# A change to a kernel

A Trainium2 kernel in Tile for eight cores. Each change is traced through the code before it is run; then its result is given, and at the end why.

## The reference

~~~python
import numpy as np
import jax
import jax.numpy as jnp
def _softmax(x, axis=-1):
    return jax.nn.softmax(x, axis=axis)
def _gelu(x):
    return jax.nn.gelu(x, approximate=True)
def _silu(x):
    return jax.nn.silu(x)
def _sigmoid(x):
    return jax.nn.sigmoid(x)
def _layernorm(x, axis=-1, eps=1e-05):
    m = jnp.mean(x, axis=axis, keepdims=True)
    v = jnp.var(x, axis=axis, keepdims=True)
    return (x - m) / jnp.sqrt(v + eps)
def _scatter_add(tgt, idx, src, axis=0):
    return tgt.at[idx].add(src)
def _segment_sum(src, seg, n):
    return jax.ops.segment_sum(src, seg, n)
kernel_name = 'mk_seq_postln_d1_jaxref_r2_810fc7'
def setup_float32(seed: int=0):
    np.random.seed(seed)
    _w = jnp.asarray
    def _L0_attn_setup():
        import jax, jax.numpy as jnp
        import numpy as np
        NUM_HEADS = 16
        key = jax.random.key(0)
        kx, kq, kk, kv = jax.random.split(key, 4)
        N, S, D = (2, 2048, 512)
        scale = 1.0 / np.sqrt(D)
        x = jax.random.normal(kx, (N, S, D), dtype=jnp.float32)
        Wq = jax.random.normal(kq, (D, D), dtype=jnp.float32) * scale
        Wk = jax.random.normal(kk, (D, D), dtype=jnp.float32) * scale
        Wv = jax.random.normal(kv, (D, D), dtype=jnp.float32) * scale
        return {'x': x, 'Wq': Wq, 'Wk': Wk, 'Wv': Wv}
    _L0_attn_in = _L0_attn_setup()
    def _L0_ffn_setup():
        import jax, jax.numpy as jnp
        import numpy as np
        MAX_VAL = 100.0
        key = jax.random.key(0)
        k1, k2, k3 = jax.random.split(key, 3)
        B, S, D_IN, D_OUT = (4, 4096, 512, 512)
        x = jax.random.normal(k1, (B, S, D_IN), dtype=jnp.float32)
        weights = jax.random.normal(k2, (D_OUT, D_IN), dtype=jnp.float32)
        scale = jnp.ones((D_OUT,), dtype=jnp.float32)
        bias = jax.random.normal(k3, (D_OUT,), dtype=jnp.float32)
        return {'x': x, 'weights': weights, 'scale': scale, 'bias': bias}
    _L0_ffn_in = _L0_ffn_setup()
    _d = {'L0_attn_x': _L0_attn_in['x'], 'L0_attn_Wq': _L0_attn_in['Wq'], 'L0_attn_Wk': _L0_attn_in['Wk'], 'L0_attn_Wv': _L0_attn_in['Wv'], 'L0_ffn_weights': _L0_ffn_in['weights'], 'L0_ffn_scale': _L0_ffn_in['scale'], 'L0_ffn_bias': _L0_ffn_in['bias']}
    _x0 = _d['L0_attn_x']
    _d['L0_attn_x'] = jax.random.normal(jax.random.fold_in(jax.random.key(0), 1), (4, 2048, 512), dtype=_x0.dtype)
    del _x0
    return _d
def reference_float32(L0_attn_x, L0_attn_Wq, L0_attn_Wk, L0_attn_Wv, L0_ffn_weights, L0_ffn_scale, L0_ffn_bias):
    def _L0_attn_ref(x, Wq, Wk, Wv):
        import jax, jax.numpy as jnp
        import numpy as np
        NUM_HEADS = 16
        N, S, D = x.shape
        H = NUM_HEADS
        hd = D // H
        q = (x @ Wq.T).reshape(N, S, H, hd).transpose(0, 2, 1, 3)
        k = (x @ Wk.T).reshape(N, S, H, hd).transpose(0, 2, 1, 3)
        v = (x @ Wv.T).reshape(N, S, H, hd).transpose(0, 2, 1, 3)
        energy = jnp.einsum('nhqd,nhkd->nhqk', q, k)
        attn = jax.nn.softmax(energy / jnp.sqrt(jnp.float32(hd)), axis=3)
        out = jnp.einsum('nhql,nhld->nhqd', attn, v)
        return out.transpose(0, 2, 1, 3).reshape(N, S, D)
    def _L0_ffn_ref(x, weights, scale, bias):
        import jax, jax.numpy as jnp
        import numpy as np
        MAX_VAL = 100.0
        w = (weights >= 0.0).astype(x.dtype) * 2.0 - 1.0
        y = jnp.einsum('bsi,oi->bso', x, w)
        y = y * scale + bias
        y = jnp.clip(y, -MAX_VAL, MAX_VAL)
        return y
    x = L0_attn_x
    x = _layernorm(x + _L0_attn_ref(x, L0_attn_Wq, L0_attn_Wk, L0_attn_Wv), axis=-1)
    x = _layernorm(x + _L0_ffn_ref(x, L0_ffn_weights, L0_ffn_scale, L0_ffn_bias), axis=-1)
    return x
_drawn_inputs = setup_float32
def setup_float32(seed=0):
    import zlib
    import numpy as np
    out = dict(_drawn_inputs(seed))
    spreads = {'L0_ffn_scale': (1.0, 0.2)}
    factors = {}
    for name, (base, spread) in spreads.items():
        noise = np.random.default_rng([zlib.crc32(name.encode()), seed]).standard_normal(out[name].shape)
        drawn = base * np.exp(spread * noise) if base else spread * noise
        out[name] = jnp.asarray(drawn.astype(out[name].dtype))
    for name, factor in factors.items():
        out[name] = (out[name] * factor).astype(out[name].dtype)
    return out
def setup_inputs():
    return {k: jnp.asarray(v).astype(jnp.bfloat16) for k, v in setup_float32(0).items()}
def reference(**inputs):
    out = reference_float32(**{k: v.astype(jnp.float32) for k, v in inputs.items()})
    return jax.tree.map(lambda v: v.astype(jnp.bfloat16), out)
~~~

## The kernel

This version passes the check below. Parts that the changes do not touch are left out, as marked.

~~~python
# ... lines 1 to 9 stand in the diff
    nc = tc.nc
    bf = mybir.dt.bfloat16
    f32 = mybir.dt.float32
    ACT = mybir.ActivationFunctionType
    ALU = mybir.AluOpType
    ET = mybir.EngineType
    PSUM = bass.MemoryType.PSUM
    x = ins["L0_attn_x"]
    Wq, Wk, Wv = ins["L0_attn_Wq"], ins["L0_attn_Wk"], ins["L0_attn_Wv"]
    Wf, fs, fb = ins["L0_ffn_weights"], ins["L0_ffn_scale"], ins["L0_ffn_bias"]
    out = outs[0]
    out_rows = out[:, :, :].rearrange("n s d -> (n s) d").rearrange("(r t p) d -> t p r d", r=8, p=128)
    of = out[:, :, :].rearrange("n s d -> (n s) d")
    scale = 1.0 / (32.0 ** 0.5)
    xf = x[:, :, :].rearrange("n s d -> (n s) d")
    pid = nc.sync.partition_id()
    own = nc.sync.snap(pid * 1024)
    oth = nc.sync.snap((pid // 2) * 2048 + ((pid + 1) % 2) * 1024)
    import contextlib
    with contextlib.ExitStack() as es:
# ... lines 30 to 37 stand in the diff
        WfT = const.tile([128, 4, 512], bf, name="WfT")
        xTs = [const.tile([128, 8, 512], bf, name=f"xT{j}") for j in range(2)]
        xT = [xTs[j // 2][:, 4 * (j % 2):4 * (j % 2) + 4, :] for j in range(4)]
        KT = const.tile([128, 4, 2048], bf, name="KT")
        QT = const.tile([128, 4, 1024], bf, name="QT")
# ... lines 43 to 49 stand in the diff
        ident = const.tile([128, 128], bf, name="ident")
        sel = const.tile([128, 4], bf, name="sel")
        ones = const.tile([128, 32], bf, name="ones")
        rall = const.tile([128, 128], f32, name="rall")
        mhalf = const.tile([128, 4], f32, name="mhalf")
        epst = const.tile([128, 1], f32, name="epst")
        nc.scalar.preload_act_table_set("natural_log_exp_and_others")
        nc.sync.dma_start(out=w0[0], in_=Wk[0:128, :])
        nc.sync.dma_start(out=w0[1], in_=Wq[0:128, :])
        nc.sync.dma_start(out=xr[:, 0:4, :], in_=xf[bass.ds(own, 512), :].rearrange("(t p) d -> p t d", p=128))
        nc.sync.dma_start(out=w0[2], in_=Wv[0:128, :])
        def load_wT(dst, src, r0, r1):
            for c in range(4):
                nc.sync.dma_start_transpose(dst[:, c, r0:r1], src[r0:r1, c * 128:(c + 1) * 128])
        def load_xT(ck):
            base = own if ck < 2 else oth
            for c in range(4):
                nc.sync.dma_start_transpose(xT[ck][:, c, :],
                                            xf[bass.ds(base + (ck % 2) * 512, 512), c * 128:(c + 1) * 128])
# ... lines 69 to 75 left out
        nc.sync.dma_start(out=xr[:, 4:8, :], in_=xf[bass.ds(own + 512, 512), :].rearrange("(t p) d -> p t d", p=128))
        warm = const.tile([128, 256], bf, name="warm")
        nc.vector.memset(warm[:], 0.0)
        nc.gpsimd.memset(ident[:], 0.0)
        nc.gpsimd.affine_select(out=ident[:], in_=ident[:], compare_op=ALU.not_equal, fill=1.0,
# ... lines 81 to 84 left out
        nc.gpsimd.memset(sel[:], 0.0)
        nc.gpsimd.affine_select(out=sel[:], in_=sel[:], compare_op=ALU.not_equal, fill=1.0,
# ... lines 87 to 93 left out
        def later(fn):
            late.append(fn)
        def run_late():
            while late:
                late.pop(0)()
        late2 = []
        def later2(fn):
            late2.append(fn)
        def run_late2():
            run_late()
            while late2:
                late2.pop(0)()
        def misc(shape=(128, 512)):
            run_late()
            return psO.tile(list(shape), f32, name="misc", tag="misc")
        def proj_K(g, ck, ps=None):
            p = ps if ps is not None else misc()
            for c in range(4):
                nc.tensor.matmul(p[:, :], lhsT=WkT[:, c, g * 128:(g + 1) * 128], rhs=xT[ck][:, c, :],
                                 start=(c == 0), stop=(c == 3))
            later(lambda: nc.vector.tensor_copy(KT[:, g, ck * 512:(ck + 1) * 512], p[:, :]))
        def proj_Q(g, j, act=False, ps=None):
            p = ps if ps is not None else misc()
            for c in range(4):
                nc.tensor.matmul(p[:, :], lhsT=WqT[:, c, g * 128:(g + 1) * 128], rhs=xT[j][:, c, :],
                                 start=(c == 0), stop=(c == 3))
            if act:
                nc.scalar.copy(QT[:, g, j * 512:(j + 1) * 512], p[:, :])
            else:
                later(lambda: nc.vector.tensor_copy(QT[:, g, j * 512:(j + 1) * 512], p[:, :]))
        def proj_V(g, ck):
            p = misc((128, 4, 128))
            for i in range(4):
                for c in range(4):
                    nc.tensor.matmul(p[:, i, :], lhsT=xT[ck][:, c, i * 128:(i + 1) * 128],
                                     rhs=WvT[:, c, g * 128:(g + 1) * 128],
                                     start=(c == 0), stop=(c == 3), skip_group_check=True)
            later(lambda: nc.vector.tensor_copy(V[:, ck * 4:(ck + 1) * 4, g * 128:(g + 1) * 128], p[:]))
        def prep_ffn(c):
            t = work.tile([128, 512], bf, name="wsgn", tag="wsgn")
            nc.vector.tensor_scalar(t[:], WfT[:, c, :], scalar1=0.0, scalar2=2.0, op0=ALU.is_ge, op1=ALU.mult)
            nc.vector.scalar_tensor_tensor(WfT[:, c, :], t[:], -1.0, scb[:], op0=ALU.add, op1=ALU.mult)
        units = []
        ustart = []
        for bi, (g, q0, qn) in enumerate(BLOCKS):
            m = 512 // qn
            ustart.append(len(units))
            for kg in range(16 // m):
                for h in range(4):
                    units.append((bi, g, kg, h, q0, qn, m))
        ustart.append(len(units))
# ... lines 145 to 162 stand in the diff
                for u in range(s, e):
                    bi, g, kg, h, q0, qn, m = units[u]
                    if k >= m:
                        continue
                    kt = kg * m + k
                    nc.tensor.matmul(t[:, u - s, k * qn:(k + 1) * qn],
                                     lhsT=KT[32 * h:32 * h + 32, g, kt * 128:(kt + 1) * 128],
                                     rhs=QT[32 * h:32 * h + 32, g, q0:q0 + qn],
# ... lines 171 to 177 stand in the diff
                nc.scalar.activation(ring[:, a % RING:a % RING + (b - a), :], t[:, a - s:b - s, :], ACT.Exp, scale=scale)
                a = b
        def emit_PV(s, e):
# ... lines 181 to 188 stand in the diff
                    bi, g, kg, h, q0, qn, m = units[u]
                    if k >= m:
                        continue
                    kt = kg * m + k
                    pv = pvt[bi][0]
                    nc.tensor.matmul(pv[32 * h:32 * h + 32, 0:qn],
                                     lhsT=V[:, kt, g * 128 + h * 32:g * 128 + h * 32 + 32],
                                     rhs=ring[:, u % RING, k * qn:(k + 1) * qn],
                                     start=(kt == 0), stop=(kt == 15), skip_group_check=True)
        def emit_add(o):
            bi, g, kg, h, q0, qn, m = units[o * 8]
            r0 = (o * 8) % RING
            if o * 8 + 8 == n_units:
                return None
            pa = work.tile([128, 2048], bf, name="pa", tag="pa", bufs=2)
            if m == 1:
                nc.vector.tensor_tensor(pa[:].rearrange("p (a b) -> p a b", a=4), ring[:, r0:r0 + 4, :],
                                        ring[:, r0 + 4:r0 + 8, :], op=ALU.add)
            else:
                nc.vector.tensor_tensor(pa[:].rearrange("p (a b) -> p a b", a=8), ring[:, r0:r0 + 8, 0:256],
                                        ring[:, r0:r0 + 8, 256:512], op=ALU.add)
            return pa
        def emit_sum(o, pa):
            bi, g, kg, h, q0, qn, m = units[o * 8]
            sm = pvt[bi][1]
            n_o = (16 // m) * 4 // 8
            oo = o - ustart[bi] // 8
            if pa is None:
                todo = []
                for a in range(2):
                    for k in range(m):
                        todo.append([ring[:, (o * 8 + a * 4 + hh) % RING, k * qn:(k + 1) * qn] for hh in range(4)])
            elif m == 1:
                todo = [[pa[:, hh * 512:(hh + 1) * 512] for hh in range(4)]]
            else:
                parts = 256 // qn
                todo = []
                for a in range(2):
                    for k in range(parts):
                        todo.append([pa[:, (a * 4 + hh) * 256 + k * qn:(a * 4 + hh) * 256 + (k + 1) * qn] for hh in range(4)])
# ... lines 229 to 235 stand in the diff
            aT = work.tile([128, 512], bf, name="aT", tag="aT", bufs=2)
            sT = work.tile([128, 512], bf, name="sT", tag="sT", bufs=2)
            nc.vector.tensor_scalar(sT[:, 0:qn], sm[:, 0:qn], scalar1=1e38, scalar2=None, op0=ALU.min)
            if act:
                nc.scalar.copy(aT[:, 0:qn], pv[:, 0:qn])
# ... lines 241 to 267 stand in the diff
                                  in1=xr[:, t0:t0 + nt, g * 128:(g + 1) * 128], op=ALU.add)
            later(fin)
        def ln_stats(src, tag, act=False):
            nt = len(src)
            mv = work.tile([128, 4, 2], f32, name="mv" + tag, tag="mv" + tag)
            for t in range(nt):
                st = work.tile([128, 6], f32, name="st", tag="st")
                nc.vector.bn_stats(st[:], src[t])
                nc.vector.bn_aggr(mv[:, t, :], st[:])
            rs = work.tile([128, 4], f32, name="rs" + tag, tag="rs" + tag)
            if act:
                lv = work.tile([128, 4], f32, name="lv" + tag, tag="lv" + tag)
                nc.scalar.activation(lv[:, 0:nt], mv[:, 0:nt, 1], ACT.Ln, bias=epst[:, 0:1])
                nc.scalar.activation(rs[:, 0:nt], lv[:, 0:nt], ACT.Exp, scale=-0.5)
                return mv, rs
            nc.gpsimd.tensor_scalar(rs[:, 0:nt], mv[:, 0:nt, 1], scalar1=1e-5, scalar2=None, op0=ALU.add)
            nc.gpsimd.tensor_tensor(out=rs[:, 0:nt], in0=rs[:, 0:nt], in1=mhalf[:, 0:nt], op=ALU.pow)
# ... lines 285 to 288 left out
        evs = [xTs[0], xTs[1], Wqk] + [const.tile([128, 8, 514 if t == 4 else 512], bf, name=f"ev{t}") for t in range(5)]
        for e in evs[3:]:
            nc.gpsimd.memset(e[:], 0.0)
        evs = [evs[3], evs[4], evs[5], evs[6], evs[0], evs[1], evs[2], evs[7]]
# ... lines 293 to 299 left out
        def ln1_apply(t, eng):
            hb[t] = work.tile([128, 512], bf, name="hb", tag="hb", bufs=4)
            ln_apply(hb[t][:], xr[:, t, :], *l1.pop(t), 0, eng)
        def h_tr(t, alloc=misc, act=False):
            p = alloc((128, 4, 128))
            for c in range(4):
                nc.tensor.matmul(p[:, c, :], lhsT=hb[t][:, c * 128:(c + 1) * 128], rhs=ident[:], start=True, stop=True,
                                 skip_group_check=True)
            hT[t] = work.tile([128, 4, 128], bf, name="hT", tag="hT", bufs=2)
            if act:
                nc.scalar.copy(hT[t][:], p[:, :, :])
            else:
                later(lambda: nc.vector.tensor_copy(hT[t][:], p[:, :, :]))
        def ffn(t, alloc=misc, eng=None):
            p = alloc((128, 512))
# ... lines 315 to 317 left out
            def fin():
                y = work.tile([128, 512], f32, name="y", tag="y", bufs=2)
                nc.vector.tensor_scalar(y[:], p[:, :], scalar1=100.0, scalar2=-100.0, op0=ALU.min, op1=ALU.max)
                h2[t] = work.tile([128, 512], f32, name="h2", tag="h2", bufs=3)
                (eng or nc.gpsimd).tensor_tensor(out=h2[t][:], in0=y[:], in1=hb[t][:], op=ALU.add)
            later(fin)
# ... lines 324 to 327 left out
        def open_cc():
            cm = tc.collective(replica_groups=[list(range(8))], shared_outs=[e[:] for e in evs], sems=8)
            ccs["cc"] = ces.enter_context(cm)
        def check_range():
            fo = work.tile([128, 514], bf, name="fo7", tag="fo7", bufs=1)
            mx = work.tile([128, 2], f32, name="mx", tag="mx", bufs=1)
# ... lines 334 to 339 left out
        def send(t, eng):
            cc = ccs["cc"]
            last = t == 7
            fo = guard["fo"] if last else work.tile([128, 512], bf, name="fo", tag="fo", bufs=3)
            ln_apply(fo[:, 0:512], h2[t][:], *l2.pop(t), 0, eng)
            for arm in tc.SwitchCoreId([ET.Pool]):
                rank = arm.logical % 8
                home = arm.logical - rank
                phys = [logical_to_physical_core_id(home + r, arm.node_id_4, trn_type="TRN2") for r in range(8)]
                masks = [get_dma_mask_from_physical(p, phys[0]) for p in phys]
                pa = PhysicalAddress.from_phys(phys[0], node_id=arm.node_id_4)
                cc.remote_dma(evs[t][:, rank, :], fo[:], remote_sem=cc.sems[t], pid=pa.pnc, routing_id=pa.rid,
                              dma_engine_mask=masks[rank])
                if rank == 0:
                    cc.wait_inc(cc.sems[t], sum(bin(m).count("1") for m in masks), acquire=[evs[t][:]])
            nc.sync.dma_start(out=out_rows[t], in_=evs[t][:, :, 0:512])
        fill = []
        chains = []
# ... lines 358 to 400 stand in the diff
                                 skip_group_check=True)
            def tr4(ps, srcs):
                for i, sr in enumerate(srcs):
                    nc.tensor.matmul(ps[:, i * 128:(i + 1) * 128], lhsT=sr, rhs=ident[:],
# ... lines 405 to 426 stand in the diff
                nc.vector.tensor_copy(WvT[:, :, 0:128], as4(m0[:]))
            at(0, lambda: (wv0(), proj_V(0, 0)))
            for i, fn in enumerate([lambda: proj_K(0, 1), lambda: proj_V(0, 1), lambda: proj_K(0, 2),
# ... lines 430 to 463 stand in the diff
                        n = shape[1] * shape[2]
                        return p[:, 0:n].rearrange("p (a b) -> p a b", a=shape[1])
# ... lines 466 to 474 stand in the diff
                         lambda t: ln2_stats(t, True), lambda t: send(t, nc.vector)]
                act = [(ch[1], ch[2]) for ch in chains] + [(q0 // 128, 0)]
                while act:
                    nxt = []
                    for t, k in act:
                        steps[k](t)
                        run_late()
                        if k + 1 < len(steps):
                            nxt.append((t, k + 1))
                    act = nxt
                    if "fo" not in guard:
                        check_range()
            n_it = (len(chunks) + 1) // 2
            next_pv = 0
            gi = 0
            pas = []
            it = 0
            while gi < len(BLOCKS) or fill:
# ... lines 493 to 499 stand in the diff
                if it > 0 and gi < len(BLOCKS):
                    for o in pas:
                        emit_sum(*o)
                    pas = []
                    if next_pv == ustart[gi + 1]:
                        g, q0, qn = BLOCKS[gi]
                        st = {}
# ... lines 507 to 525 stand in the diff
                        e = min(avail // 4 * 4, ustart[gi + 1])
                        if e > next_pv:
                            emit_PV(next_pv, e)
# ... lines 529 to 534 stand in the diff
        i32 = mybir.dt.int32
        fl = work.tile([128, 1], bf, name="fl", tag="fl", bufs=1)
        nc.vector.tensor_reduce(fl[:], evs[7][:, :, 512:513].rearrange("p r f -> p (r f)"),
                                axis=mybir.AxisListType.X, op=ALU.max)
        pf = psO.tile([128, 512], f32, name="misc", tag="misc")
        nc.tensor.matmul(pf[0:1, 0:1], lhsT=fl[:], rhs=ones[:, 0:1], start=True, stop=True)
        fi = work.tile([1, 1], i32, name="fi", tag="fi", bufs=1)
        nc.vector.tensor_scalar(fi[:], pf[0:1, 0:1], scalar1=1.0, scalar2=None, op0=ALU.min)
# ... lines 543 to 560 stand in the diff
                    p = ps("misc")
# ... lines 562 to 572 stand in the diff
                        p = ps("misc")
                        for c in range(4):
                            nc.tensor.matmul(p[:], lhsT=fT[1][:, c, g * 128:(g + 1) * 128], rhs=xT[ck][:, c, :],
                                             start=(c == 0), stop=(c == 3))
                        nc.vector.tensor_copy(KT[:, g, ck * 512:(ck + 1) * 512], p[:])
                        p = ps("misc")
                        for c in range(4):
                            nc.tensor.matmul(p[:], lhsT=xT[ck][:, c, g * 128:(g + 1) * 128], rhs=fT[2][:, c, :],
                                             start=(c == 0), stop=(c == 3))
                        nc.vector.tensor_copy(V[:, 4 * ck + g, :], p[:])
                for hf in range(2):
                    for j in range(2):
                        for g in range(4):
                            p = ps("misc")
                            for c in range(4):
                                nc.tensor.matmul(p[:], lhsT=fT[0][:, c, g * 128:(g + 1) * 128],
                                                 rhs=xT[2 * hf + j][:, c, :], start=(c == 0), stop=(c == 3))
                            nc.vector.tensor_copy(QT[:, g, j * 512:(j + 1) * 512], p[:])
                    with tc.For_i(0, 8, 1) as i:
                        qc = work.tile([128, 4, 128], bf, name="aT", tag="aT", bufs=2)
                        nc.vector.tensor_copy(qc[:], QT[:, :, bass.ds(i * 128, 128)])
                        rows = work.tile([128, 512], f32, name="y", tag="y", bufs=2)
                        for h in range(16):
                            g, r = h // 4, 32 * (h % 4)
                            sa, sb = ps("SA"), ps("SB")
                            for ck in range(4):
                                nc.tensor.matmul((sa[:, ck, :] if ck < 3 else sb[:, 0, :]),
                                                 lhsT=qc[r:r + 32, g, :], rhs=KT[r:r + 32, g, ck * 512:(ck + 1) * 512],
                                                 start=True, stop=True, skip_group_check=True)
                            m3 = work.tile([128, 4], f32, name="m3", tag="rsa")
                            nc.vector.tensor_reduce(m3[:, 0:1], sa[:].rearrange("p a b -> p (a b)"),
                                                    axis=mybir.AxisListType.X, op=ALU.max)
                            nc.vector.tensor_reduce(m3[:, 1:2], sb[:, 0, :], axis=mybir.AxisListType.X, op=ALU.max)
                            nc.vector.tensor_tensor(out=m3[:, 2:3], in0=m3[:, 0:1], in1=m3[:, 1:2], op=ALU.max)
                            nc.vector.tensor_scalar(m3[:, 3:4], m3[:, 2:3], scalar1=-scale, scalar2=None, op0=ALU.mult)
                            pe = work.tile([128, 2048], bf, name="pa", tag="pa", bufs=2)
                            nc.scalar.activation(pe[:, 0:1536], sa[:].rearrange("p a b -> p (a b)"), ACT.Exp,
                                                 scale=scale, bias=m3[:, 3:4])
                            nc.scalar.activation(pe[:, 1536:2048], sb[:, 0, :], ACT.Exp, scale=scale, bias=m3[:, 3:4])
# ... lines 612 to 618 stand in the diff
                                pT = work.tile([128, 512], bf, name="sT", tag="sT", bufs=2)
                                nc.vector.tensor_copy(pT[:], p[:])
                                for k in range(4):
                                    nc.tensor.matmul(o[:, 0:32], lhsT=pT[:, k * 128:(k + 1) * 128],
                                                     rhs=V[:, 4 * k4 + k, h * 32:(h + 1) * 32],
                                                     start=(k4 == 0 and k == 0), stop=(k4 == 3 and k == 3))
                            nc.vector.tensor_scalar(rows[:, h * 32:(h + 1) * 32], o[:, 0:32], scalar1=sm2[:, 1:2],
# ... lines 626 to 632 stand in the diff
                        tr4(p, [hbf[:, c * 128:(c + 1) * 128] for c in range(4)])
                        hTf = work.tile([128, 512], bf, name="hT", tag="hT", bufs=2)
                        nc.vector.tensor_copy(hTf[:], p[:])
                        p = ps("misc")
                        nc.tensor.matmul(p[:], lhsT=orow[:], rhs=brow[:], start=True, stop=False)
                        for c in range(4):
                            nc.tensor.matmul(p[:], lhsT=hTf[:, c * 128:(c + 1) * 128], rhs=WfT[:, c, :], start=False,
                                             stop=(c == 3))
                        yy = work.tile([128, 512], f32, name="y", tag="y", bufs=2)
                        nc.vector.tensor_scalar(yy[:], p[:], scalar1=100.0, scalar2=-100.0, op0=ALU.min, op1=ALU.max)
                        hq = work.tile([128, 512], f32, name="h2", tag="h2", bufs=3)
                        nc.vector.tensor_tensor(out=hq[:], in0=yy[:], in1=hbf[:], op=ALU.add)
                        ff = work.tile([128, 512], bf, name="fo", tag="fo", bufs=3)
                        ln_apply(ff[:], hq[:], *ln_stats([hq[:]], "b", True), 0, nc.vector)
                        nc.sync.dma_start(out=of[bass.ds(b * 2048 + hf * 1024 + i * 128, 128), :], in_=ff[:])
~~~

## The check

Each version is built for the chip and then run in the instruction-level simulator with its race detector on. The run must end, and the outputs must be finite and agree with the reference within bounds. A version can fail by a data race, a semaphore race, a deadlock, NaN or inf, wrong values, a read of memory that it has not written, or a refusal by the build. The simulator fills memory that was never written with NaN and refuses most reads of bytes that still belong to an earlier tile. Tile gives a tile its slot at its first write; tiles of one tag take their slots in the order in which the code first writes them, while other ready work may be reordered; a deadlock over slots is found when the kernel is built.

## Change 1, to the kernel above

~~~diff
--- before.py
+++ after.py
@@ -1,9 +1,11 @@
 from concourse import mybir, bass
 from concourse.libnrt import PhysicalAddress, get_dma_mask_from_physical, logical_to_physical_core_id
 N_CORES = 8
-BLOCKS = [(0, 0, 512), (0, 512, 512), (1, 0, 512), (1, 512, 512), (2, 0, 512), (3, 0, 512),
-          (2, 512, 256), (3, 512, 256), (2, 768, 256), (3, 768, 128), (3, 896, 128)]
-RING = 32
+BLOCKS = [(0, 0, 512), (0, 512, 256), (0, 768, 256), (1, 0, 256), (1, 256, 256), (1, 512, 256),
+          (2, 0, 256), (2, 256, 256), (3, 0, 256), (3, 256, 256), (1, 768, 256), (2, 512, 256),
+          (3, 512, 256), (2, 768, 256), (3, 768, 128), (3, 896, 128)]
+RING = 24
+SW = 15
 def input_shard_spec():
     return {}
 def kernel(tc, ins, outs):
@@ -30,8 +32,11 @@
         ces = es.enter_context(contextlib.ExitStack())
         const = es.enter_context(tc.tile_pool(name="const", bufs=1))
         work = es.enter_context(tc.tile_pool(name="work", bufs=3))
-        psS = es.enter_context(tc.tile_pool(name="psS", bufs=1, space=PSUM))
+        psA = es.enter_context(tc.tile_pool(name="psA", bufs=1, space=PSUM))
+        p1s = contextlib.ExitStack()
+        psB = {"w": 2}
         psO = es.enter_context(tc.tile_pool(name="psO", bufs=1, space=PSUM))
+        psB["p"] = p1s.enter_context(tc.tile_pool(name="psB1", bufs=1, space=PSUM))
         Wqk = const.tile([128, 8, 512], bf, name="Wqk")
         WqT, WkT = Wqk[:, 0:4, :], Wqk[:, 4:8, :]
         WvT = const.tile([128, 4, 512], bf, name="WvT")
@@ -43,7 +48,7 @@
         V = const.tile([128, 16, 512], bf, name="V")
         ring = const.tile([128, RING, 512], bf, name="ring")
         xr = const.tile([128, 8, 512], bf, name="xr")
-        w0 = [ring[:, 24 + i, :] for i in range(3)]
+        w0 = [ring[:, 16 + i, :] for i in range(3)]
         scb = const.tile([128, 512], bf, name="scb")
         brow = const.tile([128, 512], bf, name="brow")
         orow = const.tile([128, 128], bf, name="orow")
@@ -145,18 +150,22 @@
         n_units = len(units)
         chunks = []
         s = 0
-        sz = 3
         while s < n_units:
-            e = min(s + sz, n_units)
-            chunks.append((s, e))
-            s = e
-            sz = 5 - sz
+            for sz in (3, 2 if len(chunks) < 2 * SW else 3):
+                e = min(s + sz, n_units)
+                chunks.append((s, e))
+                s = e
+        uit = {}
+        for ci, (a, b) in enumerate(chunks):
+            for u in range(a, b):
+                uit[u] = ci // 2
         S_tiles = {}
         pvt = {}
         def emit_S(ci):
             s, e = chunks[ci]
-            big = ci % 2 == 0
-            t = psS.tile([128, 3 if big else 2, 512], f32, name="SA" if big else "SB", tag="SA" if big else "SB")
+            if s == e:
+                return
+            t = bank(ci % 2)
             S_tiles[ci] = t
             mm = max(units[u][6] for u in range(s, e))
             for k in range(mm):
@@ -171,7 +180,7 @@
                                      start=True, stop=True, skip_group_check=True)
         def emit_exp(ci):
             s, e = chunks[ci]
-            t = S_tiles.pop(ci)
+            t = S_tiles.pop(ci, None)
             a = s
             while a < e:
                 b = min(e, (a // RING + 1) * RING)
@@ -181,8 +190,11 @@
             for u in range(s, e):
                 bi, g, kg, h, q0, qn, m = units[u]
                 if kg == 0 and h == 0:
-                    pvt[bi] = (psO.tile([128, 512], f32, name="pv", tag="pv"),
-                                    psO.tile([128, 512], f32, name="sm", tag="sm"))
+                    acc = psO.tile([128, 512], f32, name="acc", tag="acc")
+                    if qn == 512:
+                        pvt[bi] = (acc[:, :], psB["p"].tile([128, 512], f32, name="sm", tag="sm")[:, :])
+                    else:
+                        pvt[bi] = (acc[:, 0:256], acc[:, 256:512])
             mm = max(units[u][6] for u in range(s, e))
             for k in range(mm):
                 for u in range(s, e):
@@ -229,7 +241,8 @@
             for i, row in enumerate(todo):
                 for hh in range(4):
                     nc.tensor.matmul(sm[32 * hh:32 * hh + 32, 0:qn], lhsT=ones[:], rhs=row[hh],
-                                     start=(oo == 0 and i == 0), stop=(oo == n_o - 1 and i == len(todo) - 1),
+                                     start=(qn == 512 and oo == 0 and i == 0),
+                                     stop=(oo == n_o - 1 and i == len(todo) - 1),
                                      skip_group_check=True)
         def group_evac(bi, g, q0, qn, act=False):
             pv, sm = pvt.pop(bi)
@@ -241,27 +254,25 @@
             else:
                 nc.vector.tensor_copy(aT[:, 0:qn], pv[:, 0:qn])
             return aT, sT
-        def group_rows(bi, g, q0, qn, aT, sT, alloc=misc):
+        def rows_sum(bi, qn, sT, p):
             nt = qn // 128
-            p = alloc((128, 4, 4))
             for t in range(nt):
-                nc.tensor.matmul(p[:, t, :], lhsT=sT[:, t * 128:(t + 1) * 128], rhs=sel[:], start=True, stop=True,
+                nc.tensor.matmul(p[:, t * 4:t * 4 + 4], lhsT=sT[:, t * 128:(t + 1) * 128], rhs=sel[:], start=True, stop=True,
                                  skip_group_check=True)
             rc0 = sum(b[2] // 32 for b in BLOCKS[:bi])
             rc = rall[:, rc0:rc0 + nt * 4].rearrange("p (t h) -> p t h", t=nt)
-            later(lambda: nc.vector.reciprocal(rc, p[:, 0:nt, :]))
+            later(lambda: nc.vector.reciprocal(rc, p[:, 0:nt * 4].rearrange("p (t h) -> p t h", t=nt)))
             return rc
-        def group_rows2(bi, g, q0, qn, aT, rc, alloc=misc):
+        def rows_val(bi, g, q0, qn, aT, rc, p):
             nt = qn // 128
-            p = alloc((128, 4, 128))
             for t in range(nt):
-                nc.tensor.matmul(p[:, t, :], lhsT=aT[:, t * 128:(t + 1) * 128], rhs=ident[:], start=True, stop=True,
-                                 skip_group_check=True)
+                nc.tensor.matmul(p[:, t * 128:(t + 1) * 128], lhsT=aT[:, t * 128:(t + 1) * 128], rhs=ident[:], start=True,
+                                 stop=True, skip_group_check=True)
             t0 = q0 // 128
             def fin():
                 an = work.tile([128, 4, 128], f32, name="an", tag="an", bufs=2)
                 nc.vector.tensor_tensor(an[:, 0:nt, :].rearrange("p t (h e) -> p t h e", h=4),
-                                        p[:, 0:nt, :].rearrange("p t (h e) -> p t h e", h=4),
+                                        p[:, 0:nt * 128].rearrange("p (t h e) -> p t h e", t=nt, h=4),
                                         rc.unsqueeze(3).to_broadcast([128, nt, 4, 32]), op=ALU.mult)
                 eng = nc.vector if bi == len(BLOCKS) - 1 else nc.gpsimd
                 eng.tensor_tensor(out=xr[:, t0:t0 + nt, g * 128:(g + 1) * 128], in0=an[:, 0:nt, :],
@@ -358,43 +369,47 @@
         STAGES = [
             (0, 1, lambda t: later2(lambda: ln1_stats(t))),
             (0, 2, lambda t: later2(lambda: ln1_apply(t, nc.vector))),
-            (1, 1, lambda t: h_tr(t)),
+            (2, 1, lambda t: h_tr(t)),
             (1, 2, lambda t: ffn(t)),
             (0, 1, lambda t: later2(lambda: ln2_stats(t))),
             (0, 1, lambda t: later2(lambda: send(t, nc.vector))),
         ]
-        def at(it, fn, light=False):
-            fill.append((it, len(fill), fn, light))
-        def run_fill(it, heavy=1):
+        def at(it, fn, kind=1):
+            fill.append((it, len(fill), fn, kind))
+        def run_fill(it, slot):
             fill.sort(key=lambda z: (z[0], z[1]))
-            keep = []
-            todo = []
+            free = [1]
+            def ok(kind):
+                if kind == 0:
+                    return slot == 1
+                if free[0] and (slot == 1 or kind == 2):
+                    free[0] = 0
+                    return True
+                return False
+            todo, keep = [], []
             for f in fill:
-                if f[0] <= it and (f[3] or heavy > 0):
-                    todo.append(f[2])
-                    heavy -= not f[3]
-                else:
-                    keep.append(f)
+                (todo if f[0] <= it and ok(f[3]) else keep).append(f)
             fill[:] = keep
-            for fn in todo:
-                fn()
+            for f in todo:
+                f[2]()
             for ch in list(chains):
                 due, t, k = ch
-                hv, gap, fn = STAGES[k]
-                if due > it or (hv and heavy <= 0):
+                kind, gap, fn = STAGES[k]
+                if due > it or not ok(kind):
                     continue
-                heavy -= hv
                 fn(t)
                 ch[0], ch[2] = it + gap, k + 1
                 if ch[2] == len(STAGES):
                     chains.remove(ch)
         def bank(i):
-            if i < 3:
-                return psS.tile([128, 3, 512], f32, name="SA", tag="SA")
-            return psS.tile([128, 2, 512], f32, name="SB", tag="SB")
+            if i == 0:
+                return psA.tile([128, 3, 512], f32, name="SA", tag="SA")
+            return psB["p"].tile([128, psB["w"], 512], f32, name="SB", tag="SB")
         with tc.manual_schedule(engines={ET.PE, ET.Activation, ET.DVE}):
             def po(tag):
                 return psO.tile([128, 512], f32, name=tag, tag=tag)
+            def sm1():
+                return psB["p"].tile([128, 512], f32, name="sm", tag="sm")
             wm = po("misc")
             for i in range(22):
                 nc.tensor.matmul(wm[:, 0:256], lhsT=warm[:, 0:128], rhs=warm[:, 0:256], start=True, stop=True,
@@ -405,22 +420,22 @@
                                      start=True, stop=True, skip_group_check=True)
             def as4(ps):
                 return ps.rearrange("p (c d) -> p c d", c=4)
-            p = po("pv")
+            p = po("acc")
             tr4(p, [w0[0][:, c * 128:(c + 1) * 128] for c in range(4)])
             nc.vector.tensor_copy(WkT[:, :, 0:128], as4(p[:]))
-            p = po("sm")
+            p = sm1()
             tr4(p, [w0[1][:, c * 128:(c + 1) * 128] for c in range(4)])
             nc.scalar.copy(WqT[:, :, 0:128], as4(p[:]))
-            spots = [bank(0)[:, 0, :], bank(3)[:, 0, :], po("misc"), po("pv")]
+            spots = [bank(0)[:, 0, :], bank(1)[:, 0, :], po("misc"), po("acc")]
             for c in range(4):
                 tr4(spots[c], [xr[:, t, c * 128:(c + 1) * 128] for t in range(4)])
                 if c % 2 == 0:
                     nc.vector.tensor_copy(xT[0][:, c, :], spots[c][:, :])
                 else:
                     nc.scalar.copy(xT[0][:, c, :], spots[c][:, :])
-            proj_K(0, 0, ps=po("sm"))
+            proj_K(0, 0, ps=sm1())
             run_late()
-            proj_Q(0, 0, act=True, ps=bank(3)[:, 0, :])
+            proj_Q(0, 0, act=True, ps=bank(1)[:, 0, :])
             def wv0():
                 m0 = misc()
                 tr4(m0, [w0[2][:, c * 128:(c + 1) * 128] for c in range(4)])
@@ -430,34 +445,35 @@
                                     lambda: proj_V(0, 2), lambda: proj_K(0, 3), lambda: proj_V(0, 3),
                                     lambda: proj_Q(0, 1)]):
                 at([1, 3, 4, 6, 7, 9, 11][i], fn)
-            first = {1: 2, 2: 4, 3: 5}
-            second = {1: 3, 2: 6, 3: 7}
+            first = {1: 3, 2: 6, 3: 8}
+            second = {1: 5, 2: 11, 3: 12}
+            it_cc = uit[ustart[10]] + 2
             order = []
             for g in range(1, 4):
                 u0 = ustart[first[g]]
-                order.append((u0 / 5 - 3, lambda g=g: proj_Q(g, 0)))
-                order.append((min(ustart[second[g]] / 5 - 3, 72), lambda g=g: proj_Q(g, 1)))
+                order.append((uit[u0] - 3, lambda g=g: proj_Q(g, 0)))
+                order.append((min(uit[ustart[second[g]]] - 3, it_cc - 4), lambda g=g: proj_Q(g, 1)))
                 for ck in range(4):
-                    order.append(((u0 + 16 * ck) / 5 - 2.5, lambda g=g, ck=ck: proj_K(g, ck)))
-                    order.append(((u0 + 16 * ck) / 5 - 1.5, lambda g=g, ck=ck: proj_V(g, ck)))
+                    order.append((uit[u0 + 8 * ck] - 2.5, lambda g=g, ck=ck: proj_K(g, ck)))
+                    order.append((uit[u0 + 8 * ck] - 0.5, lambda g=g, ck=ck: proj_V(g, ck)))
             order.sort(key=lambda z: z[0])
             slot = 10.0 ** 9
             for dl, fn in reversed(order):
-                slot = min(slot - 1.5, dl)
+                slot = min(slot - 1.1, dl)
                 at(int(slot), fn)
             for c in range(4):
-                at(66 + 2 * c, lambda c=c: later2(lambda: prep_ffn(c)), True)
-            at(78, open_cc, True)
+                at(uit[ustart[8]] + 2 * c, lambda c=c: later2(lambda: prep_ffn(c)), 0)
+            at(it_cc, open_cc, 0)
             def tail(st):
                 g, q0, qn = BLOCKS[-1]
                 cnt = [0]
                 def alloc(shape):
                     cnt[0] += 1
-                    tg = ["pv", "SA", "sm", "SB", "misc"][cnt[0] % 5]
+                    tg = ["acc", "SA", "misc", "SB"][cnt[0] % 4]
                     if tg == "SA":
                         p = bank(0)[:, 0, :]
                     elif tg == "SB":
-                        p = bank(3)[:, 0, :]
+                        p = bank(1)[:, 0, :]
                     else:
                         p = po(tg)
                     if len(shape) == 3:
@@ -466,9 +482,9 @@
                     return p
                 bi = len(BLOCKS) - 1
                 run_late2()
-                rc = group_rows(bi, g, q0, qn, st["a"], st["s"], alloc)
+                rc = rows_sum(bi, qn, st["s"], alloc((128, 512)))
                 run_late()
-                group_rows2(bi, g, q0, qn, st["a"], rc, alloc)
+                rows_val(bi, g, q0, qn, st["a"], rc, alloc((128, 512)))
                 run_late()
                 steps = [lambda t: ln1_stats(t, True), lambda t: ln1_apply(t, nc.vector),
                          lambda t: h_tr(t, alloc, True), lambda t: ffn(t, alloc, nc.vector),
@@ -493,7 +509,7 @@
                 if 2 * it < len(chunks):
                     emit_S(2 * it)
                     emit_exp(2 * it)
-                run_fill(it)
+                run_fill(it, 1)
                 if 2 * it + 1 < len(chunks):
                     emit_S(2 * it + 1)
                     emit_exp(2 * it + 1)
@@ -507,19 +523,30 @@
                         run_late()
                         st["a"], st["s"] = group_evac(gi, g, q0, qn, act=gi == len(BLOCKS) - 1)
                         def r1(bi=gi, g=g, q0=q0, qn=qn, st=st):
-                            st["r"] = group_rows(bi, g, q0, qn, st["a"], st["s"])
+                            st["r"] = rows_sum(bi, qn, st["s"], misc())
                         def r2(bi=gi, g=g, q0=q0, qn=qn, st=st):
-                            group_rows2(bi, g, q0, qn, st["a"], st["r"])
+                            rows_val(bi, g, q0, qn, st["a"], st["r"], misc())
+                        def r12(bi=gi, g=g, q0=q0, qn=qn, st=st):
+                            p = misc()
+                            rc = rows_sum(bi, qn, st["s"], p[:, 256:512])
+                            rows_val(bi, g, q0, qn, st["a"], rc, p[:, 0:256])
                         if gi == len(BLOCKS) - 1:
                             gi += 1
                             tail(st)
                             break
-                        at(it + 1, r1)
-                        at(it + 2, r2)
+                        if gi == 0:
+                            p1s.close()
+                            psB["p"] = es.enter_context(tc.tile_pool(name="psB2", bufs=1, space=PSUM))
+                            psB["w"] = 3
+                            assert it == SW - 1
+                            at(it + 1, r1, 2)
+                            at(it + 2, r2, 2)
+                        else:
+                            at(it + 1, r12, 2)
                         if g == 3:
                             t0, nt = q0 // 128, qn // 128
                             for t in range(nt):
-                                chains.append([it + (5 if nt == 4 else 3) + 3 * t, t0 + t, 0])
+                                chains.append([it + 3 + 3 * t, t0 + t, 0])
                         gi += 1
                     else:
                         avail = chunks[min(2 * it - 1, len(chunks) - 1)][1]
@@ -529,6 +556,7 @@
                         for o in range(next_pv // 8, e // 8):
                             pas.append((o, emit_add(o)))
                         next_pv = e
+                run_fill(it, 2)
                 run_late2()
                 it += 1
         ces.close()
@@ -543,18 +571,15 @@
         flag = nc.values_load(fi[0:1, 0:1], min_val=0, max_val=1)
         with tc.If(flag > 0):
             def ps(tag):
-                if tag == "SA":
-                    return psS.tile([128, 3, 512], f32, name="SA", tag="SA")
-                if tag == "SB":
-                    return psS.tile([128, 2, 512], f32, name="SB", tag="SB")
+                if tag in ("SA", "SB"):
+                    return bank(0 if tag == "SA" else 1)
                 return psO.tile([128, 512], f32, name=tag, tag=tag)
             def tr4(p, srcs):
                 for i, sr in enumerate(srcs):
                     nc.tensor.matmul(p[:, i * 128:(i + 1) * 128], lhsT=sr, rhs=ident[:], start=True, stop=True,
                                      skip_group_check=True)
-            nat = ring[:, 12:16, :]
-            xrow = ring[:, 16:32, :]
-            fT = [ring[:, 4 * i:4 * i + 4, :] for i in range(3)]
+            nat = evs[1][:, 4:8, :]
+            fT = [evs[0][:, 0:4, :], evs[0][:, 4:8, :], evs[1][:, 0:4, :]]
             for W, dst in zip((Wq, Wk, Wv), fT):
                 nc.sync.dma_start(out=nat, in_=W[:, :].rearrange("(t p) d -> p t d", p=128))
                 for c in range(4):
@@ -562,11 +587,12 @@
                     tr4(p, [nat[:, t, c * 128:(c + 1) * 128] for t in range(4)])
                     nc.vector.tensor_copy(dst[:, c, :], p[:])
             with tc.For_i(0, 4, 1) as b:
-                nc.sync.dma_start(out=xrow, in_=xf[bass.ds(b * 2048, 2048), :].rearrange("(t p) d -> p t d", p=128))
+                for hf in range(2):
+                    nc.sync.dma_start(out=evs[2 + hf][:], in_=xf[bass.ds(b * 2048 + hf * 1024, 1024), :].rearrange("(t p) d -> p t d", p=128))
                 for ck in range(4):
                     for c in range(4):
                         p = ps("misc")
-                        tr4(p, [xrow[:, 4 * ck + t, c * 128:(c + 1) * 128] for t in range(4)])
+                        tr4(p, [evs[2 + ck // 2][:, 4 * (ck % 2) + t, c * 128:(c + 1) * 128] for t in range(4)])
                         nc.vector.tensor_copy(xT[ck][:, c, :], p[:])
                 for ck in range(4):
                     for g in range(4):
@@ -612,7 +638,7 @@
                             sm2 = work.tile([128, 2], f32, name="sm2", tag="lvb")
                             nc.vector.tensor_reduce(sm2[:, 0:1], pe[:], axis=mybir.AxisListType.X, op=ALU.add)
                             nc.vector.reciprocal(sm2[:, 1:2], sm2[:, 0:1])
-                            o = ps("pv")
+                            o = ps("acc")
                             for k4 in range(4):
                                 p = ps("misc")
                                 tr4(p, [pe[:, (4 * k4 + k) * 128:(4 * k4 + k + 1) * 128] for k in range(4)])
@@ -626,7 +652,7 @@
                                                     scalar2=None, op0=ALU.mult)
                         hp = work.tile([128, 512], f32, name="h2", tag="h2", bufs=3)
                         nc.vector.tensor_tensor(out=hp[:], in0=rows[:],
-                                                in1=xrow[:, bass.ds(i + hf * 8, 1), :].rearrange("p a d -> p (a d)"), op=ALU.add)
+                                                in1=evs[2 + hf][:, bass.ds(i, 1), :].rearrange("p a d -> p (a d)"), op=ALU.add)
                         hbf = work.tile([128, 512], bf, name="hb", tag="hb", bufs=4)
                         ln_apply(hbf[:], hp[:], *ln_stats([hp[:]], "a", True), 0, nc.vector)
                         p = ps("misc")
~~~

### Trace

1. Hunks in order.
 - `BLOCKS` goes from 11 to 16 entries, `RING` from 32 to 24, `SW = 15` is new.
 - PSUM pools: `psA` (SA), `psO` (misc, acc), `psB1` (SB, sm), later `psB2`. `w0` moves to ring slots 16 to 18.
 - Chunks are 3+2 units, then 3+3. `uit` maps a unit to its iteration. `emit_S` takes `bank(ci % 2)`; `emit_exp` tolerates an empty chunk.
 - `emit_PV` and `emit_sum`: one `acc` bank holds pv and sm for qn below 512, and `start` is dropped on those sums.
 - `rows_sum` and `rows_val` take a PSUM slice; `STAGES`, `at` and `run_fill` get kinds and two slots.
 - Preamble tags, projection deadlines, tail tags, the `r12` path and the pool switch change.
 - The fallback uses `evs` instead of the ring.

2. PSUM total. Phase one: SA 3, misc 1, acc 1, SB 2, sm 1, which is 8 banks. Phase two: 3 + 2 + SB 3 = 8. The Trainium skill's PSUM page gives 8 banks of 2 KiB, so both fit exactly. In SBUF the ring shrinks by 8 KiB and nothing shown grows.

3. Units: block 0 has 64, thirteen 256-wide blocks have 32 each (416), two 128-wide blocks 16 each; 512 in all. `ustart` = 0, 64, 96, 128, 160, 192, 224, 256, 288, 320, 352, 384, 416, 448, 480, 496, 512. Each group covers 1024 queries, so `rall` needs 4096/32 = 128 columns, its width.

4. Does `assert it == SW - 1` hold? Iterations 0 to 14 carry 5 units. At iteration 13, `avail` = 65, so e = 64. At 14 the last sums are emitted, `next_pv == 64`, evacuation follows: it = 14. Chunk 29 (two units) and its exp were emitted earlier in that iteration, so no S tile of `psB1` is pending. Its `sm` is read by `group_evac` before `p1s.close()`. `psB1` was the last pool opened, so its release leaves a stack in order. Iteration 15 is the first with a 3-unit second chunk, and `psB["w"] = 3` is then set.

5. Can exp overwrite a ring slot before its last reader is emitted? For it ≥ 15 the end of units is E = 6·it − 9. The condition is E − 24 ≤ units already added, a multiple of 8. Early, it 5: E = 30, need 6, have 16. At 18: E = 99, need 75, have 80. At 21, after the evacuation at 20: E = 117, need 93, have 96. At 32, after the one at 31: E = 183, need 159, have 160.
 In general, a boundary B is reached with E two iterations after the evacuation trip's predecessor at most B + 23, so E − 24 < B. Elsewhere the need lags by 12 and rounding costs at most 7. The condition holds throughout.
 Adds start at slots 0, 8 or 16, so `ring[:, r0:r0 + 8, ...]` never wraps. At most two adds come from one iteration (next_pv B to at most B + 16), matching `pa` bufs=2. The last octet, with `pa` None, has no later writer.

6. Shared `acc` bank: are sums without `start` wrong? The PSUM page says a first matmul clears the bits of the whole bank in its quadrant, and a matmul without it overwrites where the bit is clear. `start=(kt == 0)` fires for each h in its own 32 partitions. `e` is a multiple of 4, so all four heads start in one `emit_PV`, k = 0 first. The block's first sums come one iteration later, find columns 256 upward clear, overwrite, then add. No second start happens in that bank until the next block's tile. For qn = 512, `sm` is its own bank with its own start. With m = 4, columns 0:128 and 256:384 are disjoint. Closed.

7. Bank conflicts. In the last block, `nc.scalar.copy(aT...)` and the vector `min` read the two halves of one bank. The PSUM page says two engines reading one bank collide, so order matters. Both are views of one `acc` tile, and same-bank accesses by two engines within one tensor are serialised by the framework. In `r12`, both matmul sets are emitted before the reciprocal and `fin`, as both readers go through `later`; those two are on one engine, with the `rc` dependency tracked.

8. Projection order: does any S or PV precede its projection? The fixed list at 0, 1, 3, 4, 6, 7, 9, 11 meets units 16, 32, 48, 64, read at iterations 3, 6, 9, 12. V for kt 4 is emitted at 3 and first used at 4.
 The backward spacing gives Q(1,0) 17, K 18, V 19, then 21, 22, 23, 24, 25, 26, Q(1,1) 31; group 2 from 33 to 42; group 3 from 44 to 53; the two Q(·,1) at 57 and 59. No two integers coincide (a value at 21.0, 37.0 or 48.0 may round down, into a free iteration).

9. May `r12` steal slot 1? It is due at 21, 26, 32, 37, 42, 48, 53, 58. If it sorts first at 21, K(1,1) slips to 22, K(1,2) 23, V(1,1) 24, K(1,3) 25, V(1,2) 26, V(1,3) 27. A late projection then sorts ahead and `r12` takes slot 2. Needs: K at 25, 26, 27; V at 26, 28, 29. All met.
 Group 2 with the same slip: K at 38, 39, 41 against 41, 42, 43; V(2,1) at 40 against 42, V(2,3) at 43 against 45. Group 3: K(3,2) 51 against 53, K(3,3) 52 against 54, V(3,1) 50 against 53, V(3,2) 53 against 54, V(3,3) 54 against 56. Copies flush in `run_late2` at the end of the iteration. Holds.

10. Collective. `it_cc` = uit[352] + 2 = 63. `xTs` and `Wqk` become receive buffers then; the last projections are at 59, or 60 with a slip. Chain t = 0 starts at 60 and reaches `send` no earlier than 67, after `open_cc`. `prep_ffn` at 50 to 56 precedes the first `ffn`, at 65.

11. Do chains see complete `xr` rows? Block 8 evacuates at 57, `r12` runs at 58, stats at 60. For t = 2, 3 the blocks (0,0), (1,256), (2,256) come earlier. For t = 6, 7, blocks 2, 10 and 13 precede 14 and 15. Block 14's `r12` runs in the iteration after its evacuation, while block 15 needs at least two more to reach the tail.

12. Slots and deadlock. `acc` is freed by `group_evac` before the next `emit_PV`. `misc()` runs the pending readers before the next writer, so two per iteration are safe. `aT` and `sT` have two slots and blocks evacuate at least two iterations apart. In the tail, four tags cycle and `run_late` follows each step, so no reader is queued behind the tile replacing its source.

13. Preamble and fallback. `w0` slots 16 to 18 are first overwritten at iteration 3, after `wv0` at 0. `sm1`, `bank(1)` and `acc` tiles are evacuated in order. In the fallback, `fT` and `nat` partition `evs[0]` and `evs[1]`; `evs[2 + hf]` is [128, 8, 512], matching the 1024-row DMA. These are plain const tiles distinct from `xT` (evs 4 and 5). `psB2` stays open in `es`, so `bank(1)` still works.

14. No step leads to a failure. The riskiest new access is the sums without `start` in the shared bank, closed by `start=(kt == 0)` on all four quadrants an iteration before. Next is the pool switch in the middle of the manual schedule, closed by the iteration count of step 4. The tightest count is the ring at iteration 32, with one unit spare. Left-out lines (`check_range`, loads) keep some doubt. The forecast is a pass.

Verdict before the run: it passes the check (chance of passing: 80 in 100).

### Result

The version passed the check.

## Why change 1 passed

A near version gave wrong values:

~~~text
AssertionError: relative error 3.245787e-02 > 2e-2
assert 0.03245786521117006 < 0.02
~~~

From that version to this one:

~~~diff
--- before.py
+++ after.py
@@ -242,5 +242,6 @@
                 for hh in range(4):
                     nc.tensor.matmul(sm[32 * hh:32 * hh + 32, 0:qn], lhsT=ones[:], rhs=row[hh],
-                                     start=(oo == 0 and i == 0), stop=(oo == n_o - 1 and i == len(todo) - 1),
+                                     start=(qn == 512 and oo == 0 and i == 0),
+                                     stop=(oo == n_o - 1 and i == len(todo) - 1),
                                      skip_group_check=True)
         def group_evac(bi, g, q0, qn, act=False):
~~~

The riskiest place is the shared bank: `pvt[bi] = (acc[:, 0:256], acc[:, 256:512])` puts the running PV product and the running exp sum in one PSUM bank, on the same quadrants `32 * hh`.

The deciding rule is the Trainium skill's PSUM page. A matmul that starts a group clears the written bits of the whole 2 KiB bank on its quadrant, and a later matmul without a start overwrites where the bit is clear.

Only PV's `start=(kt == 0)` fires there, at least one iteration before the block's first sum. The sums find columns from 256 up clear, overwrite once, then add.

The near version differs only in `start=(oo == 0 and i == 0)`. There the first sum of a block cleared the PV bits too, and the next PV matmul overwrote its partial product. In a 256-wide block that first sum covers one octet, so at least key tiles 0 to 3 of 16 were dropped from the numerator while the denominator kept all 16. The message, `relative error 3.245787e-02 > 2e-2`, fits finite wrong values; it names no bank, but that line is the only difference. `qn == 512 and` removes this clear and keeps the start where `sm` has its own bank.

In the kernel before the change, pv and sm were separate tiles.

On a chip. No chip run of this version is shown, and a pass in the simulator leaves that open.

The trace in hindsight. Right, and by the real cause. Step 6 decided it: it placed both groups in one bank, showed that PV's start precedes the first sum, and found no second start in that bank.

Recounted: 13 blocks of 256 give 416 of the 512 units; the assertion meets it = 14; at iteration 32 the ring needs 159 units added and has 160, and iteration 48 (255 against 256) is equally tight; the slipped projections meet their needs.

The pass settles the doubt over the pool switch and the ring reuse in the simulator. Step 9 left the tie order open with an "If" and covered it by the slipped case. Step 14 marked the left-out lines; no verdict rested on them.

To carry over. When a change moves two accumulations that are open at once into one PSUM bank on the same quadrants, check that only the first matmul issued there carries the start flag, and that it precedes the other group's first matmul.
